# A change to a kernel

A Trainium2 kernel in raw Bass. Each change is traced through the code before it is run; then its result is given, and at the end why.

## The inputs

From the reference program:

~~~python
kernel_name = 'mk_hybrid_d1_jaxref_r8_b96e72'
~~~

The reference program's inputs, by name, type and shape:

~~~text
L0_attn_a_input_data: float32 [16, 256, 128]
L0_attn_a_qk: float32 [128, 128]
L0_attn_a_ov: float32 [128, 128]
L0_attn_b_ln1_g: float32 [128]
L0_attn_b_ln1_b: float32 [128]
L0_attn_b_w_in: float32 [128, 512]
L0_attn_b_w_conv: float32 [256, 4]
L0_attn_b_b_conv: float32 [256]
L0_attn_b_w_xproj: float32 [256, 96]
L0_attn_b_w_dt: float32 [64, 256]
L0_attn_b_b_dt: float32 [256]
L0_attn_b_A_log: float32 [256, 16]
L0_attn_b_Dp: float32 [256]
L0_attn_b_w_out: float32 [256, 128]
L0_attn_b_ln2_g: float32 [128]
L0_attn_b_ln2_b: float32 [128]
L0_attn_b_w_ff1: float32 [128, 512]
L0_attn_b_b_ff1: float32 [512]
L0_attn_b_w_ff2: float32 [512, 128]
L0_attn_b_b_ff2: float32 [128]
L0_ffn_Wg: float32 [128, 8]
L0_ffn_W1: float32 [8, 128, 256]
L0_ffn_W2: float32 [8, 256, 128]
~~~

## The kernel

This version passes the check below. Parts that the changes do not touch are left out, as marked.

~~~python
from contextlib import ExitStack
import concourse.bass as bass
from concourse import mybir
P = 128
ALU = mybir.AluOpType
ACT = mybir.ActivationFunctionType
AX = mybir.AxisListType.X
F32 = mybir.dt.float32
BF16 = mybir.dt.bfloat16
I32 = mybir.dt.int32
EPS = 1e-5
MASKED = -1e30
TOP_BIT = 29
class Chain:
    def __init__(self, eng, sem):
        self.eng, self.sem = eng, sem
        self.base, self.i, self.per, self.trips, self.k = 0, None, 0, 0, 0
    def loop(self, i, per, trips):
        self.base += self.k
        self.i, self.per, self.trips, self.k = i, per, trips, 0
# ... lines 21 to 24 left out
    def step(self, ins):
        ins.then_inc(self.sem, 1)
        self.k += 1
    def wait(self):
        at = self.base + self.k
        self.eng.wait_ge(self.sem, at if self.i is None else self.i * self.per + at)
    def link(self, ins):
        self.step(ins)
        self.wait()
def hybrid_kernel(nc, x_in, qk, ov, ln1_g, ln1_b, w_in, w_conv, b_conv, w_xproj, w_dt, b_dt, A_log, Dp, w_out,
                  ln2_g, ln2_b, w_ff1, b_ff1, w_ff2, b_ff2, Wg, W1, W2, out, routed_in, routed_out):
    B, S, D = x_in.shape
    T = B * S
    NT = T // P
    E = Wg.shape[1]
    F = W1.shape[2]
    FC = F // P
    CAP = max(1, T // E)
    RT = (T + E * (P - 1)) // P
    DI, TAPS = w_conv.shape
    NB = DI // P
    N = A_log.shape[1]
    R = w_dt.shape[0]
    FF = w_ff1.shape[1]
    FFC = FF // P
    G = 512
    NG = T // G
    GT = G // P
    GB = G // S
    PAD = TAPS - 1
    SP_ = S + PAD
    BC3 = 3 * 2 * N
    assert NT * E == 256 and RT % 3 == 0 and BC3 == 96 and S == 2 * P
    with ExitStack() as ctx:
        def sb(name, shape, dt=F32):
            return ctx.enter_context(nc.sbuf_tensor(name, shape, dt))
        def sem(name):
            return ctx.enter_context(nc.semaphore(name))
        bank = [ctx.enter_context(nc.psum_tensor(f"bank{k}", [P, 512], F32)) for k in range(4)]
        decay_ps = ctx.enter_context(nc.psum_tensor("decay_ps", [P, 2, NB, G], F32))
        bank += [decay_ps[:, s, b, :] for s in range(2) for b in range(NB)]
        bank = [b[:, :] for b in bank]
        X = sb("X", [P, NT, D])
# ... lines 68 to 71 left out
        delta, du, xm, zs = r_delta, r_du, r_xm, r_zs
        W1s = r_du[:, 0, 0:E * F].rearrange("p (e f) -> p e f", e=E)
# ... lines 74 to 76 left out
        XA = r_delta[:, 0, :].rearrange("p (j d) -> p j d", j=NT)
# ... lines 78 to 84 left out
        def carve(at, *shape):
            n = 1
            for k in shape:
                n *= k
            names = " ".join("abcd"[:len(shape)])
            v = work[:, at:at + n]
            if len(shape) > 1:
                v = v.rearrange(f"p ({names}) -> p {names}", **dict(zip("abcd", shape)))
            return v
        xn_a = carve(0, 2, 2, P)
        xT_a = carve(512, 2, S)
        uv_a = carve(1024, 2, 512)
        sc_a = carve(2048, 2, 384)
        pr_a = carve(2816, 2, 384)
        pT_a = carve(3584, 2, 384)
        xs = carve(0, 2, GT, P)
        xsT = carve(1024, 2, G)
        pe = carve(2048, E, NT)
        prob = carve(2304, E, NT)
        fA = carve(2560, E, NT)
        fB = carve(2816, E, NT)
        fC = carve(3072, E, NT)
        incl = carve(3328, E, NT)
        sel = carve(3584, E, NT)
        tl = carve(3840, NT)
        xin = carve(4096, 3, P)
        rxT = carve(4480, 3, P)
        rh = carve(0, 3, F)
# ... lines 113 to 123 stand in the diff
        C_bc = carve(5120, 2, G)
        hT = carve(2048, FFC, G)
        ygs = carve(2048, 2, NB, G)
        ident = sb("ident", [P, P])
        ones_b = sb("ones_b", [P, P], BF16)
        below_b = sb("below_b", [P, P], BF16)
        flag_b = sb("flag_b", [P, E, NT], BF16)
# ... lines 131 to 133 left out
        kk = sb("kk", [P, RT, E])
        etab = sb("etab", [P, RT], I32)
# ... lines 136 to 141 left out
        one_c = sb("one_c", [P, 1])
# ... lines 143 to 150 left out
        rs2 = sb("rs2", [P, NT])
        nmr2 = sb("nmr2", [P, NT])
# ... lines 153 to 156 left out
        g1, b1 = sb("g1", [P, 1]), sb("b1", [P, 1])
        g2, b2 = sb("g2", [P, 1]), sb("b2", [P, 1])
        win_s = sb("win_s", [P, 2 * DI])
        wfold = sb("wfold", [P, TAPS, DI])
        dBu = [dBu0, wfold[:, :, :].rearrange("p k c -> p (k c)").rearrange("p (b t) -> p b t", b=NB)]
        bconv_s = sb("bconv_s", [P, NB])
        wx_s = sb("wx_s", [P, NB, R + 2 * N])
        wbc3 = sb("wbc3", [P, NB, BC3])
        wdt_s = sb("wdt_s", [R, DI])
        bdt_s = sb("bdt_s", [P, NB])
# ... lines 167 to 176 left out
        bc_parts = sb("bc_parts", [BC3, T], BF16)
# ... lines 178 to 198 left out
        s_conv_ps = sem("s_conv_ps")
        class Turn:
            def __init__(self, tag):
                self.xs = sem(f"{tag}_xs")
                self.ps = sem(f"{tag}_ps")
                self.xT = sem(f"{tag}_xT")
        class Ffn:
            def __init__(self, l):
                self.turn = Turn(f"f{l}")
                self.copied = sem(f"f{l}_copied")
                self.logits = sem(f"f{l}_logits")
                self.shifted = sem(f"f{l}_shifted")
                self.exps = sem(f"f{l}_exps")
                self.flags = sem(f"f{l}_flags")
# ... lines 213 to 219 stand in the diff
                self.h = sem(f"f{l}_h")
                self.hT_ps = sem(f"f{l}_hT_ps")
# ... lines 222 to 234 stand in the diff
        m_bc = sem("m_bc")
        m_raw_ps = sem("m_raw_ps")
        m_raw = sem("m_raw")
        m_soft = sem("m_soft")
        m_delta = sem("m_delta")
        m_du = sem("m_du")
# ... lines 241 to 252 left out
        d_turn = Turn("d")
# ... lines 254 to 256 left out
        d_x = sem("d_x")
# ... lines 258 to 270 left out
        def apart(eng, semaphore, value):
            eng.wait_ge(semaphore, value)
            eng.sem_inc(s_passed, 1)
# ... lines 274 to 276 left out
        def _(sp):
            for q in range(4):
                a, b = q * NT // 4, (q + 1) * NT // 4
                sp.dma_start(X[:, a:b, :], x_tiles[:, a:b, :]).then_inc(s_x, 16)
            sp.dma_start(qk_s[:, :], qk).then_inc(s_attn_w, 16)
            sp.dma_start(ov_s[:, :], ov).then_inc(s_attn_w, 16)
            def experts(n):
                sp.dma_start(W1s, W1.rearrange("e d f -> d e f")).then_inc(s_experts[n], 16)
                for c in range(FC):
                    sp.dma_start(W2s[:, :, c, :], W2[:, c * P:(c + 1) * P, :].rearrange("e p d -> p e d")).then_inc(
                        s_experts[n], 16)
            experts(0)
            def ld(dst, src):
                sp.dma_start(dst, src).then_inc(s_weights, 16)
            with nc.allow_non_contiguous_dma(reason="small weights"):
                ld(Wg_s[:, :], Wg)
                for v, w in ((g1, ln1_g), (b1, ln1_b), (g2, ln2_g), (b2, ln2_b)):
# ... lines 294 to 296 left out
                ld(bconv_s[:, :], b_conv.rearrange("(b p) -> p b", p=P))
                ld(wx_s[:, :, :], w_xproj.rearrange("(b p) r -> p b r", p=P))
                ld(wdt_s[:, :], w_dt)
                ld(bdt_s[:, :], b_dt.rearrange("(b p) -> p b", p=P))
                ld(Aneg[:, :, :], A_log.rearrange("(b p) n -> p b n", p=P))
                ld(Dp_s[:, :], Dp.rearrange("(b p) -> p b", p=P))
                ld(wout_s[:, :, :], w_out.rearrange("(b p) d -> p b d", p=P))
                ld(wff1_s[:, :], w_ff1)
                ld(bff1_s[:, :], b_ff1.rearrange("(c p) -> p c", p=P))
                ld(wff2_s[:, :, :], w_ff2.rearrange("(c p) d -> p c d", p=P))
                ld(bff2_s[0:1, :], b_ff2.rearrange("(a d) -> a d", a=1))
            sp.wait_ge(s_zeros, 1)
# ... lines 309 to 333 stand in the diff
            routed_tiles(ffn[1])
            for q in range(4):
                a, b = q * NT // 4, (q + 1) * NT // 4
                sp.wait_ge(ffn[1].added, q + 1)
                sp.dma_start(out_tiles[:, a:b, :], X[:, a:b, :]).then_inc(s_out, 16)
            sp.wait_ge(s_out, 64)
        @block.gpsimd
        def _(pool):
            ch = Chain(pool, g_chain)
            pool.memset(Y[:, 0, :], 0.0).then_inc(s_zeros, 1)
            ch.step(pool.memset(ident[:, :], 0.0))
            ch.step(pool.memset(below_b[:, :], 1.0))
            ch.step(pool.memset(mask[:, :], 0.0))
            ch.step(pool.memset(resets[:, :, :], 1.0))
            ch.step(pool.memset(pick[:, :, :], 0.0))
            ch.step(pool.memset(ones_b[:, :], 1.0))
            ch.step(pool.memset(ones_row[:, :], 1.0))
            ch.step(pool.memset(one_c[:, :], 1.0))
            ch.step(pool.iota(em8[:, :, :], [[1, E], [0, NT]], base=-E, channel_multiplier=0,
# ... lines 353 to 355 left out
            ch.step(pool.affine_select(out=ident[:, :], in_=ident[:, :], compare_op=ALU.not_equal, fill=1.0, base=0,
                                       pattern=[[-1, P]], channel_multiplier=1))
            ch.step(pool.affine_select(out=below_b[:, :], in_=below_b[:, :], compare_op=ALU.is_gt, fill=0.0, base=0,
                                       pattern=[[1, P]], channel_multiplier=-1))
            ch.step(pool.affine_select(out=mask[:, P:S], in_=mask[:, P:S], compare_op=ALU.is_ge, fill=MASKED, base=0,
                                       pattern=[[-1, P]], channel_multiplier=1))
            ch.step(pool.memset(resets[:, :, 0:1], 0.0))
            for part in range(3):
                ch.link(pool.affine_select(out=pick[:, :, :], in_=pick[:, :, :], compare_op=ALU.not_equal, fill=1.0,
                                           base=-2 * N * part, pattern=[[-1, 2 * N], [0, P]], channel_multiplier=1))
            pool.sem_inc(s_const, 1)
            pool.sem_inc(c_hC, 2)
            def routed(f):
                pool.wait_ge(f.routed, 1)
                pool.wait_ge(s_routed_clear, 16)
                pool.wait_ge(f.copied, NG + 2)
                for j in range(NT):
# ... lines 373 to 389 stand in the diff
                    pool.wait_ge(c_h, g * N + (n + 3))
                    pool.wait_ge(c_C_sb, g * N + (n + 1))
                    pool.tensor_tensor(h[:, n % 4], h[:, n % 4], col(C_bc[:, s]).broadcast_to([P, NB, G]),
                                       ALU.mult).then_inc(c_hC, 1)
            routed(ffn[1])
        @block.scalar
        def _(act):
            ch = Chain(act, a_chain)
            A = nc.scalar.activation
            act.wait_ge(s_const, 1)
            act.preload_act_table(ACT.Exp)
            with act.Fori(0, B // 2) as i:
                for s in range(2):
                    act.wait_ge(a_uv_ps, i * 2 + (s + 1))
                    A(uv_a[:, s], bank[2 + s], ACT.Copy).then_inc(a_uv, 1)
                for s in range(2):
                    act.wait_ge(a_max, i * 4 + (2 * s + 2))
                    A(pr_a[:, s, 0:P], sc_a[:, s, 0:P], ACT.Exp, scale=-1.0, bias=nmax[:, s, 0:1],
                      accum_out=psum_e[:, s, 0:1])
                    A(pr_a[:, s, P:P + S], sc_a[:, s, P:P + S], ACT.Exp, scale=-1.0, bias=nmax[:, s, 1:2],
                      accum_out=psum_e[:, s, 1:2]).then_inc(a_exp, 1)
            def route_ffn(f):
                act.sem_inc(f.copied, 2)
                with act.Fori(0, NG // 2) as i:
                    for s in range(2):
                        apart(act, f.turn.xs, i * 2 + (s + 1))
                        A(XN[:, bass.ds(i * (2 * GT) + s * GT, GT), :], xs[:, s], ACT.Copy).then_inc(f.copied, 1)
                act.wait_ge(f.shifted, 1)
                A(pe, pe, ACT.Exp).then_inc(f.exps, 1)
                act.preload_act_table(ACT.Gelu)
# ... lines 420 to 447 stand in the diff
                for n in range(N):
                    s = n % 2
                    apart(act, c_h, g * N + (n + 1))
                    for b in range(NB):
                        d = delta[:, b, bass.ds(g * G, G)].rearrange("p (q t) -> p q t", q=GB)[:, :, 1:S]
                        o = decay_ps[:, s, b, :].rearrange("p (q t) -> p q t", q=GB)[:, :, 1:S]
                        last = A(o, d, ACT.Exp, scale=Aneg[:, b, n:n + 1])
                    last.then_inc(c_decay, 1)
                    act.wait_ge(c_C, g * N + (n + 1))
                    act.wait_ge(c_hC, g * N + (n + 1))
                    A(C_bc[:, s], bank[3], ACT.Copy).then_inc(c_C_sb, 1)
            with act.Fori(0, NG // 2) as i:
                for s in range(2):
                    if s == 0:
                        act.wait_ge(c_gated, NG + 1)
                    apart(act, p_xa, i * 2 + (s + 1))
                    A(ygs[:, s], xm[:, :, bass.ds(i * (2 * G) + s * G, G)], ACT.Copy).then_inc(p_yg, 1)
            act.preload_act_table(ACT.Gelu_apprx_tanh)
            with act.Fori(0, NG) as g:
                for c in range(FFC):
                    act.wait_ge(d_h_ps, g * FFC + (c + 1))
                    A(hT[:, c], bank[2 + c], ACT.Gelu_apprx_tanh, bias=bff1_s[:, c:c + 1]).then_inc(d_h, 1)
            route_ffn(ffn[1])
        @block.vector
        def _(dve):
# ... lines 473 to 495 left out
            def all_stats(tile):
# ... lines 497 to 502 left out
                ch.wait()
            def normed(dst, src, j, r, m):
                return V.tensor_scalar(dst, src[:, bass.ds(j, 1), :].rearrange("p a d -> p (a d)"),
                                       r[:, bass.ds(j, 1)], m[:, bass.ds(j, 1)], ALU.mult, ALU.add)
# ... lines 507 to 510 left out
            with dve.Fori(0, B // 2) as i:
# ... lines 512 to 515 left out
                for s in range(2):
                    dve.wait_ge(a_xT_ps, i * 2 + (s + 1))
                    V.tensor_copy(xT_a[:, s], bank[s][:, 0:S]).then_inc(a_xT, 1)
                for s in range(2):
                    apart(dve, a_sc_ps, i * 2 + (s + 1))
                    V.tensor_tensor_reduce(sc_a[:, s, 0:P], bank[4 + s][:, 0:P], mask[:, P:S], -1.0 / D ** 0.5,
                                           3e38, ALU.add, ALU.min, nmax[:, s, 0:1]).then_inc(a_max, 1)
                    V.tensor_tensor_reduce(sc_a[:, s, P:P + S], bank[4 + s][:, P:P + S], mask[:, :], -1.0 / D ** 0.5,
                                           3e38, ALU.add, ALU.min, nmax[:, s, 1:2]).then_inc(a_max, 1)
# ... lines 525 to 528 left out
                for s in range(2):
# ... lines 530 to 532 left out
                    for k in range(2):
                        xt = X[:, bass.ds(i * 4 + (2 * s + k), 1), :].rearrange("p a d -> p (a d)")
# ... lines 535 to 538 left out
            ch.wait()
            def turned(turn, src, r, m, done, copied=None):
                with dve.Fori(0, NG // 2) as i:
                    for s in range(2):
                        if copied is not None:
                            dve.wait_ge(copied, i * 2 + (s + 1))
                        for q in range(GT):
                            last = normed(xs[:, s, q, :], src, i * (2 * GT) + (s * GT + q), r, m)
                        last.then_inc(turn.xs, 1)
                    for s in range(2):
                        dve.wait_ge(turn.ps, i * 2 + (s + 1))
                        done(i, s).then_inc(turn.xT, 1)
            def route_ffn(f, last_layer):
# ... lines 552 to 555 left out
                dve.wait_ge(f.logits, 2 * (NG // 2))
                ch.link(V.tensor_reduce(tl, by_tile(logits), AX, ALU.max))
                V.tensor_tensor(pe, logits, over_experts(tl), ALU.subtract).then_inc(f.shifted, 1)
# ... lines 559 to 563 left out
                for k in range(TOP_BIT, -1, -1):
                    ch.link(V.tensor_tensor(flag_b[:, :, :], prob, over_tiles(cand[:, :].bitcast(F32)), ALU.is_ge))
                    with nc.allow_low_precision(reason="counts up to 32 are exact"):
                        V.tensor_reduce(cnt_b[:, :], flag_b[:, :, :], AX, ALU.add).then_inc(f.flags, 1)
# ... lines 568 to 575 left out
                with nc.allow_low_precision(reason="counts up to 32 are exact"):
                    V.tensor_reduce(cnt_b[:, :], above, AX, ALU.add).then_inc(f.flags, 1)
# ... lines 578 to 603 left out
                ch.link(V.tensor_tensor(fB, fB, em8[:, :, :], ALU.mult))
# ... lines 605 to 608 left out
                ch.link(V.tensor_scalar(e8i[:, :], incl[:, :, NT - 1], float(P - 1), None, ALU.add))
                ch.link(V.tensor_scalar(e8i[:, :], e8i[:, :], P.bit_length() - 1, None, ALU.logical_shift_right))
                ch.step(V.memset(e8[:, 2], 1.0))
                ch.link(V.tensor_copy(e8[:, 1], e8i[:, :]))
                ch.link(V.tensor_tensor_scan(e8[:, 3], e8[:, 2], e8[:, 1], 0.0, ALU.mult, ALU.add))
                ch.link(V.tensor_tensor(e8[:, 4], e8[:, 3], e8[:, 1], ALU.subtract))
                ch.link(V.tensor_scalar(e8[:, 5], e8[:, 4], float(P), None, ALU.mult))
                ch.link(V.tensor_tensor(fC, fC, over_tiles(e8[:, 5]), ALU.add))
                ch.link(V.tensor_tensor(fC, fC, fA, ALU.mult))
                ch.link(V.tensor_reduce(pos_f[:, :], by_tile(fC), AX, ALU.add))
                ch.link(V.tensor_tensor(kcmp[:, :, :], col(e8[:, 3]).broadcast_to([P, RT, E]), kk[:, :, :], ALU.is_le))
# ... lines 620 to 636 stand in the diff
                        xt = X[:, bass.ds(j, 1), :].rearrange("p a d -> p (a d)")
                        last = V.scalar_tensor_tensor(out=xt, in0=Y[:, bass.ds(j, 1), :].rearrange("p a d -> p (a d)"),
                                                      scalar=gate[:, bass.ds(j, 1)], in1=xt, op0=ALU.mult,
                                                      op1=ALU.add)
                        ch.loop(j - q * (NT // 4), 1, NT // 4)
                        ch.step(last)
                    ch.end()
                    ch.wait()
                    V.memset(t32[:, 0:1], 0.0).then_inc(f.added, 1)
            route_ffn(ffn[0], False)
            all_stats(X)
            norm_factors()
            ch.link(V.tensor_scalar(var4[:, :], var4[:, :], 0.25, None, ALU.mult))
            ch.link(V.tensor_tensor(var4[:, :], var4[:, :], rs[:, :], ALU.mult))
            ch.link(V.tensor_tensor(var4[:, :], var4[:, :], rs[:, :], ALU.mult))
            ch.link(V.tensor_scalar(vv[:, :], var4[:, :], 1.0, EPS, ALU.mult, ALU.add))
            rsqrt(vv, rs2)
            ch.link(V.tensor_tensor(rs2[:, :], rs2[:, :], rs[:, :], ALU.mult))
            ch.link(V.scalar_tensor_tensor(out=nmr2[:, :], in0=mean2[:, :], scalar=-0.5, in1=rs2[:, :],
                                           op0=ALU.mult, op1=ALU.mult))
            dve.wait_ge(s_weights, 16 * (N_WEIGHTS - 1))
            for k in range(TAPS):
                if k % 2 == 0:
                    dve.wait_ge(s_conv_ps, k // 2 + 1)
                V.tensor_tensor(wfold[:, k, :], win_s[:, 0:DI], bank[6 + k // 2][:, (k % 2) * DI:(k % 2 + 1) * DI],
                                ALU.mult).then_inc(s_weights_prep, 1)
            for b in range(NB):
                for c in range(3):
                    V.tensor_copy(wbc3[:, b, c * 2 * N:(c + 1) * 2 * N], wx_s[:, b, R:R + 2 * N]).then_inc(
                        s_weights_prep, 1)
# ... lines 667 to 697 stand in the diff
            dve.wait_ge(c_h, 1)
            dve.sem_inc(c_h, 1)
            dve.sem_inc(c_dBu, 1)
            dve.sem_inc(c_gated, 1)
            dve.wait_ge(m_du, NG)
            def times_B(g, n):
                m = g * N + n
                dve.wait_ge(c_h, m + 1)
                dve.wait_ge(c_B, m + 1)
                V.tensor_tensor(dBu[n % 2], du[:, :, tokens_of(g, n)], col(bank[2]).broadcast_to([P, NB, G]),
                                ALU.mult).then_inc(c_dBu, 1)
            def scan(g, n):
                m = g * N + n
# ... lines 711 to 713 left out
                V.tensor_tensor_scan(h[:, n % 4].rearrange("p b t -> p (b t)"),
                                     decay_ps[:, n % 2].rearrange("p b t -> p (b t)"),
                                     dBu[n % 2].rearrange("p b t -> p (b t)"), 0.0, ALU.mult, ALU.add).then_inc(c_h, 1)
            def gated(g):
                dve.wait_ge(c_y, g * N + (N + 4))
                at = tokens_of(g, 0)
# ... lines 720 to 731 left out
            for n in range(2, N):
                if n + 1 < N:
                    times_B(NG - 1, n + 1)
                scan(NG - 1, n)
            gated(NG - 1)
            with dve.Fori(0, NG // 2) as i:
                ch.loop(i, 2 * GT, NG // 2)
                for s in range(2):
                    for q in range(GT):
                        j = i * (2 * GT) + (s * GT + q)
                        ch.step(normed(XA[:, bass.ds(j, 1), :].rearrange("p a d -> p (a d)"), X, j, rs, nmr))
                    ch.wait()
                    dve.wait_ge(p_out_ps, i * 2 + (s + 1))
                    xa = XA[:, bass.ds(i * (2 * GT) + s * GT, GT), :]
                    V.tensor_tensor(xa, xa, bank[s].rearrange("p (q d) -> p q d", q=GT), ALU.add).then_inc(p_xa, 1)
            ch.end()
# ... lines 748 to 767 stand in the diff
            mm, tr = nc.tensor.matmul, nc.tensor.transpose
            pe_.wait_ge(s_const, 1)
            pe_.wait_ge(s_attn_w, 32)
            with pe_.Fori(0, B // 2) as i:
                for s in range(2):
                    pe_.wait_ge(a_xn, i * 2 + (s + 1))
                    for k in range(2):
                        last = tr(bank[s][:, k * P:(k + 1) * P], xn_a[:, s, k, :], ident[:, :])
                    last.then_inc(a_xT_ps, 1)
                for s in range(2):
                    pe_.wait_ge(a_xT, i * 2 + (s + 1))
                    mm(bank[2 + s][:, 0:S], qk_s[:, :], xT_a[:, s], start=True, stop=True)
                    for k in range(2):
                        last = mm(bank[2 + s][:, S + k * P:S + (k + 1) * P], xT_a[:, s, k * P:(k + 1) * P],
# ... lines 782 to 801 left out
            def turned(turn, then):
                with pe_.Fori(0, NG // 2) as i:
                    for s in range(2):
                        pe_.wait_ge(turn.xs, i * 2 + (s + 1))
                        for q in range(GT):
                            last = tr(bank[s][:, q * P:(q + 1) * P], xs[:, s, q, :], ident[:, :])
                        last.then_inc(turn.ps, 1)
                    for s in range(2):
                        pe_.wait_ge(turn.xT, i * 2 + (s + 1))
                        then(i, s)
            def route_ffn(f, n):
                def logits(i, s):
                    for q in range(GT):
                        j = i * (2 * GT) + (s * GT + q)
                        o = bank[2][:, 0:E * NT].rearrange("p (e j) -> p e j", e=E)[:, :, bass.ds(j, 1)]
                        last = mm(o.rearrange("p e a -> p (e a)"), xsT[:, s, q * P:(q + 1) * P], Wg_s[:, :],
                                  start=True, stop=True)
                    last.then_inc(f.logits, 1)
                turned(f.turn, logits)
                def count():
                    return mm(bank[3][:, 0:E], ones_b[:, :], cnt_b[:, :], start=True, stop=True)
                for k in range(TOP_BIT + 2):
                    pe_.wait_ge(f.flags, k + 1)
                    count().then_inc(f.counts, 1)
                flags = flag_b[:, :, :].rearrange("p e j -> p (e j)")
                for n_flags in (32, 33):
                    pe_.wait_ge(f.flags, n_flags)
                    mm(bank[0][:, 0:E * NT], below_b[:, :], flags, start=True, stop=True)
# ... lines 830 to 858 stand in the diff
                          start=True, stop=True)
# ... lines 860 to 893 stand in the diff
                mm(bank[2], pick[:, n % N, :], bc_parts[:, tokens_of(g, n)], start=True, stop=True).then_inc(c_B, 1)
            def pick_C(g, n):
                if n > 0:
                    pe_.wait_ge(c_C_sb, g * N + n)
                mm(bank[3], pick[:, N + n % N, :], bc_parts[:, tokens_of(g, n)], start=True, stop=True).then_inc(
                    c_C, 1)
            def sum_state(g, n):
                if n == 0:
                    pe_.wait_ge(c_gated, g + 1)
                    for b in range(NB):
                        mm(bank[b], diagD[:, b, :], xm[:, b, tokens_of(g, 0)], start=True, stop=False)
                pe_.wait_ge(c_hC, g * N + (n + 3))
                for b in range(NB):
                    last = mm(bank[b], ident[:, :], h[:, n % 4, b, :], start=False, stop=(n == N - 1))
# ... lines 908 to 914 left out
            with pe_.Fori(0, NG - 1) as g:
                for n in range(2, N + 2):
# ... lines 917 to 919 left out
            for n in range(2, N + 2):
                sum_state(NG - 1, n - 2)
                if n + 2 < N:
                    pick_B(NG - 1, n + 2)
                if n + 1 < N:
                    pick_C(NG - 1, n + 1)
            for s in range(2):
                pe_.sem_inc(p_xa, 1)
            with pe_.Fori(0, NG // 2) as i:
                for s in range(2):
                    pe_.wait_ge(p_yg, i * 2 + (s + 1))
                    for q in range(GT):
                        for b in range(NB):
# ... lines 933 to 954 stand in the diff
        "L0_attn_b_b_dt", "L0_attn_b_A_log", "L0_attn_b_Dp", "L0_attn_b_w_out", "L0_attn_b_ln2_g",
        "L0_attn_b_ln2_b", "L0_attn_b_w_ff1", "L0_attn_b_b_ff1", "L0_attn_b_w_ff2", "L0_attn_b_b_ff2",
        "L0_ffn_Wg", "L0_ffn_W1", "L0_ffn_W2"]
def kernel(**inputs):
    import numpy as _np
    import concourse.bacc as _bacc
# ... lines 961 to 970 left out
    rows = (tokens + experts * (P - 1)) // P * P
    args.append(nc.dram_tensor("out_0", shape, _mybir.dt.float32, kind="ExternalOutput").ap())
    for name in ("routed_in", "routed_out"):
        args.append(nc.dram_tensor(name, (rows, shape[2]), _mybir.dt.float32, kind="Internal").ap())
# ... lines 975 to 977 left out
~~~

## The check

Each version is built for the chip and then run in the instruction-level simulator with its race detector on. The run must end, and the outputs must be finite and agree with the reference within bounds. A version can fail by a data race, a semaphore race, a deadlock, NaN or inf, wrong values, a read of memory that it has not written, or a refusal by the build. The simulator fills memory that was never written with NaN and refuses most reads of bytes that still belong to an earlier tile.

## Change 1, to the kernel above

~~~diff
--- before.py
+++ after.py
@@ -113,11 +113,10 @@
         rhT = carve(768, 3, F)
         ry = carve(1536, 3, P)
         dtT = carve(0, 2, G)
-        bcr = carve(1024, 2, G)
-        sx = carve(2048, NB, G)
-        ab = carve(3072, NB, G)
-        ex = carve(4096, NB, G)
-        bc_hi = carve(5120, G // 2).bitcast(BF16)[0:BC3]
+        bcr = carve(1024, 1, G)
+        bc_hi = carve(1536, G // 2).bitcast(BF16)[0:BC3]
+        pos_part = carve(1792, 2, NB, G)
+        ln_part = carve(3840, 2, NB, G)
         xaT = carve(2048, B, SP_)
         h = carve(0, 4, NB, G)
         dBu0 = carve(4096, NB, G)
@@ -213,7 +212,7 @@
                 self.counts = sem(f"f{l}_counts")
                 self.routed = sem(f"f{l}_routed")
                 self.scattered = sem(f"f{l}_scattered")
-                self.loaded = [sem(f"f{l}_loaded{s}") for s in range(3)]
+                self.loaded = sem(f"f{l}_loaded")
                 self.x_ps = sem(f"f{l}_x_ps")
                 self.x = sem(f"f{l}_x")
                 self.h_ps = sem(f"f{l}_h_ps")
@@ -222,13 +221,15 @@
                 self.hT = sem(f"f{l}_hT")
                 self.y_ps = sem(f"f{l}_y_ps")
                 self.y = sem(f"f{l}_y")
-                self.stored = [sem(f"f{l}_stored{s}") for s in range(3)]
+                self.stored = sem(f"f{l}_stored")
                 self.gathered = [sem(f"f{l}_gathered{q}") for q in range(4)]
                 self.added = sem(f"f{l}_added")
         ffn = [Ffn(0), Ffn(1)]
         m_turn = Turn("m")
         m_xc_ps = sem("m_xc_ps")
-        m_silu = sem("m_silu")
+        m_xc = sem("m_xc")
+        m_z_ps = sem("m_z_ps")
+        m_z = sem("m_z")
         m_dt_ps = sem("m_dt_ps")
         m_dt = sem("m_dt")
         m_bc_ps = sem("m_bc_ps")
@@ -309,25 +310,21 @@
             sp.dma_start(routed_in.rearrange("(k p) d -> p k d", p=P),
                          col(Y[:, 0, :]).broadcast_to([P, RT, D])).then_inc(s_routed_clear, 16)
             def routed_tiles(f):
-                def load(i, s):
-                    sp.wait_ge(f.x_ps, i * 3 + (s + 1))
-                    sp.dma_start(xin[:, s, :], routed_in[bass.ds(i * (3 * P) + s * P, P), :]).then_inc(
-                        f.loaded[s], 16)
-                def store(i, s):
-                    sp.wait_ge(f.y, i * 3 + (s + 1))
-                    sp.dma_start(routed_out[bass.ds(i * (3 * P) + s * P, P), :], ry[:, s, :]).then_inc(
-                        f.stored[s], 16)
+                def rows(r, i):
+                    return r[bass.ds(i * (3 * P), 3 * P), :].rearrange("(k p) d -> p k d", p=P)
+                def load(i):
+                    sp.dma_start(xin, rows(routed_in, i)).then_inc(f.loaded, 16)
+                def store(i):
+                    sp.wait_ge(f.y, i + 2)
+                    sp.dma_start(rows(routed_out, i), ry).then_inc(f.stored, 16)
                 sp.wait_ge(f.scattered, 16 * NT)
-                for s in range(3):
-                    sp.sem_inc(f.stored[s], 16)
-                    load(0, s)
+                sp.sem_inc(f.stored, 16)
+                load(0)
                 with sp.Fori(0, RT // 3 - 1) as i:
-                    for s in range(3):
-                        load(i + 1, s)
-                    for s in range(3):
-                        store(i, s)
-                for s in range(3):
-                    store(RT // 3 - 1, s)
+                    sp.wait_ge(f.x_ps, i + 1)
+                    load(i + 1)
+                    store(i)
+                store(RT // 3 - 1)
             routed_tiles(ffn[0])
             sp.wait_ge(c_gated, NG + 1)
             experts(1)
@@ -373,17 +370,19 @@
                     pool.indirect_dma_start(out=routed_in, out_offset=bass.IndirectOffsetOnAxis(
                         ap=pos[:, j:j + 1], axis=0), in_=XN[:, j, :], in_offset=None,
                         bounds_check=RT * P - 1).then_inc(f.scattered, 16)
-                for s in range(3):
-                    pool.wait_ge(f.stored[s], 16 * (RT // 3 + 1))
+                pool.wait_ge(f.stored, 16 * (RT // 3 + 1))
                 for j in range(NT):
                     pool.indirect_dma_start(out=Y[:, j, :], out_offset=None, in_=routed_out,
                                             in_offset=bass.IndirectOffsetOnAxis(ap=pos[:, j:j + 1], axis=0),
                                             bounds_check=RT * P - 1).then_inc(f.gathered[j * 4 // NT], 16)
             routed(ffn[0])
-            with pool.Fori(0, NG) as g:
-                pool.wait_ge(m_delta, g + 1)
-                pool.tensor_tensor(du[:, :, bass.ds(g * G, G)], delta[:, :, bass.ds(g * G, G)],
-                                   xm[:, :, bass.ds(g * G, G)], ALU.mult).then_inc(m_du, 1)
+            with pool.Fori(0, NG // 2) as i:
+                for s in range(2):
+                    at = bass.ds(i * (2 * G) + s * G, G)
+                    pool.wait_ge(m_soft, i * 2 + (s + 1))
+                    pool.tensor_tensor(delta[:, :, at], pos_part[:, s], ln_part[:, s], ALU.add).then_inc(m_delta, 1)
+                    pool.wait_ge(m_delta, i * 2 + (s + 3))
+                    pool.tensor_tensor(du[:, :, at], delta[:, :, at], xm[:, :, at], ALU.mult).then_inc(m_du, 1)
             with pool.Fori(0, NG) as g:
                 for n in range(N):
                     s = n % 2
@@ -420,28 +419,37 @@
                 with act.Fori(0, RT // 3) as i:
                     for s in range(3):
                         act.wait_ge(f.h_ps, i * 3 + (s + 1))
-                        A(rh[:, s], bank[3 + s][:, 0:F], ACT.Gelu).then_inc(f.h, 1)
+                        A(rh[:, s], bank[s][:, 0:F], ACT.Gelu).then_inc(f.h, 1)
             route_ffn(ffn[0])
             act.wait_ge(s_weights, 16 * (N_WEIGHTS - 1))
             ch.link(A(Aneg[:, :, :], Aneg[:, :, :], ACT.Exp))
             ch.link(A(Aneg[:, :, :], Aneg[:, :, :], ACT.Copy, scale=-1.0))
             act.preload_act_table(ACT.Silu)
+            with act.Fori(0, NG) as g:
+                at = bass.ds(g * G, G)
+                apart(act, m_xc_ps, g + 1)
+                for b in range(NB):
+                    last = A(xm[:, b, at], bank[2 + b], ACT.Silu, bias=bconv_s[:, b:b + 1])
+                last.then_inc(m_xc, 1)
+                apart(act, m_z_ps, g + 1)
+                for b in range(NB):
+                    last = A(zs[:, b, at], bank[4 + b], ACT.Silu)
+                last.then_inc(m_z, 1)
+            act.preload_act_table_set("natural_log_exp_and_others")
+            act.sem_inc(m_delta, 2)
             with act.Fori(0, NG // 2) as i:
-                for s in range(2):
-                    at = bass.ds(i * (2 * G) + s * G, G)
-                    apart(act, m_xc_ps, i * 2 + (s + 1))
+                ch.loop(i, 2 * (NB + 1), NG // 2)
+                for s in range(2):
+                    apart(act, m_delta, i * 2 + (s + 1))
+                    act.wait_ge(m_raw_ps, i * 2 + (s + 1))
                     for b in range(NB):
-                        A(xm[:, b, at], bank[2 + b], ACT.Silu, bias=bconv_s[:, b:b + 1])
+                        ch.step(A(ln_part[:, s, b], bank[4 + 2 * s + b], ACT.Abs, bias=bdt_s[:, b:b + 1]))
                     for b in range(NB):
-                        last = A(zs[:, b, at], bank[4 + b], ACT.Silu)
-                    last.then_inc(m_silu, 1)
-            act.preload_act_table_set("natural_log_exp_and_others")
-            with act.Fori(0, NG) as g:
-                ch.loop(g, 2, NG)
-                act.wait_ge(m_raw, g + 1)
-                ch.link(A(ab, sx, ACT.Abs))
-                ch.link(A(ex, ab, ACT.Exp, scale=-1.0))
-                A(ab, ex, ACT.Ln, bias=one_c[:, 0:1]).then_inc(m_soft, 1)
+                        last = A(pos_part[:, s, b], bank[4 + 2 * s + b], ACT.Relu, bias=bdt_s[:, b:b + 1])
+                    last.then_inc(m_raw, 1)
+                    ch.wait()
+                    ch.link(A(ln_part[:, s], ln_part[:, s], ACT.Exp, scale=-1.0))
+                    A(ln_part[:, s], ln_part[:, s], ACT.Ln, bias=one_c[:, 0:1]).then_inc(m_soft, 1)
             ch.end()
             act.wait_ge(m_du, NG)
             with act.Fori(0, NG) as g:
@@ -620,17 +628,22 @@
                 ch.link(V.tensor_reduce(ktab[:, :], kcmp[:, :, :], AX, ALU.add))
                 ch.link(V.tensor_scalar(etab[:, :], ktab[:, :], float(E - 1), None, ALU.min))
                 V.tensor_copy(pos[:, :], pos_f[:, :]).then_inc(f.routed, 1)
-                with dve.Fori(0, RT // 3) as i:
-                    for s in range(3):
-                        dve.wait_ge(f.x_ps, i * 3 + (s + 4))
-                        V.tensor_copy(rxT[:, s], bank[s][:, 0:P]).then_inc(f.x, 1)
+                def turned_tiles(i):
+                    dve.wait_ge(f.x_ps, i + 1)
+                    V.tensor_copy(rxT, bank[6][:, 0:3 * P].rearrange("p (s t) -> p s t", s=3)).then_inc(f.x, 1)
+                def tiles(i, more):
+                    if more:
+                        turned_tiles(i + 1)
                     for s in range(3):
                         dve.wait_ge(f.hT_ps, i * 3 + (s + 1))
-                        V.tensor_copy(rhT[:, s], bank[s][:, 0:F]).then_inc(f.hT, 1)
-                    for s in range(3):
-                        dve.wait_ge(f.y_ps, i * 3 + (s + 1))
-                        dve.wait_ge(f.stored[s], i * 16 + 16)
-                        V.tensor_copy(ry[:, s], bank[3 + s][:, 0:P]).then_inc(f.y, 1)
+                        V.tensor_copy(rhT[:, s], bank[3 + s][:, 0:F]).then_inc(f.hT, 1)
+                    dve.wait_ge(f.stored, i * 16 + 16)
+                    dve.wait_ge(f.y_ps, i + 1)
+                    V.tensor_copy(ry, bank[7][:, 0:3 * P].rearrange("p (s d) -> p s d", s=3)).then_inc(f.y, 1)
+                turned_tiles(0)
+                with dve.Fori(0, RT // 3 - 1) as i:
+                    tiles(i, True)
+                tiles(RT // 3 - 1, False)
                 for q in range(4):
                     dve.wait_ge(f.gathered[q], 16 * NT // 4)
                     with dve.Fori(q * NT // 4, (q + 1) * NT // 4) as j:
@@ -667,31 +680,31 @@
                 V.tensor_scalar(diagD[:, b, :], ident[:, :], Dp_s[:, b:b + 1], None, ALU.mult).then_inc(
                     s_weights_prep, 1)
             ch.link(V.memset(xaT[:, :, 0:PAD], 0.0))
-            def into_xaT(i, s):
-                return V.tensor_scalar(xaT[:, bass.ds(i * (2 * GB) + s * GB, GB), PAD:SP_],
-                                       bank[s].rearrange("p (q t) -> p q t", q=GB), g1[:, 0:1], b1[:, 0:1],
-                                       ALU.mult, ALU.add)
-            turned(m_turn, X, rs2, nmr2, into_xaT)
+            def normed_group(g):
+                for q in range(GT):
+                    last = normed(xs[:, 0, q, :], X, g * GT + q, rs2, nmr2)
+                last.then_inc(m_turn.xs, 1)
+                dve.wait_ge(m_turn.ps, g + 1)
+                V.tensor_scalar(xaT[:, bass.ds(g * GB, GB), PAD:SP_], bank[0].rearrange("p (q t) -> p q t", q=GB),
+                                g1[:, 0:1], b1[:, 0:1], ALU.mult, ALU.add).then_inc(m_turn.xT, 1)
             with dve.Fori(0, NG) as g:
-                dve.wait_ge(m_dt_ps, g + 1)
-                V.tensor_copy(dtT[0:R, 0], bank[0][0:R, :]).then_inc(m_dt, 1)
-                dve.wait_ge(m_bc_ps, g + 1)
-                at = bass.ds(g * G, G)
-                ch.loop(g, 6, NG)
-                ch.link(V.tensor_copy(bc_hi[:, :], bank[1][0:BC3, :]))
-                ch.step(V.tensor_copy(bc_parts[0:2 * N, at], bc_hi[0:2 * N, :]))
-                ch.link(V.tensor_tensor(bcr[0:BC3, 0], bank[1][0:BC3, :], bc_hi[:, :], ALU.subtract))
-                ch.link(V.tensor_copy(bc_hi[:, :], bcr[0:BC3, 0]))
-                ch.step(V.tensor_copy(bc_parts[2 * N:4 * N, at], bc_hi[2 * N:4 * N, :]))
-                ch.link(V.tensor_tensor(bcr[0:BC3, 1], bcr[0:BC3, 0], bc_hi[:, :], ALU.subtract))
-                V.tensor_copy(bc_parts[4 * N:6 * N, at], bcr[4 * N:6 * N, 1]).then_inc(m_bc, 1)
-                dve.wait_ge(m_raw_ps, g + 1)
-                for b in range(NB):
-                    last = V.tensor_scalar(sx[:, b], bank[2 + b], bdt_s[:, b:b + 1], None, ALU.add)
-                last.then_inc(m_raw, 1)
-                dve.wait_ge(m_soft, g + 1)
-                V.scalar_tensor_tensor(out=delta[:, :, at], in0=sx, scalar=0.0, in1=ab, op0=ALU.max,
-                                       op1=ALU.add).then_inc(m_delta, 1)
+                normed_group(g)
+            with dve.Fori(0, NG // 2) as i:
+                ch.loop(i, 2 * 6, NG // 2)
+                for s in range(2):
+                    dve.wait_ge(m_dt_ps, i * 2 + (s + 1))
+                    V.tensor_copy(dtT[0:R, s], bank[s][0:R, :]).then_inc(m_dt, 1)
+                    dve.wait_ge(m_bc_ps, i * 2 + (s + 1))
+                    at = bass.ds(i * (2 * G) + s * G, G)
+                    bc, rest = bank[2 + s][0:BC3, :], bcr[0:BC3, 0]
+                    ch.link(V.tensor_copy(bc_hi[:, :], bc))
+                    ch.step(V.tensor_copy(bc_parts[0:2 * N, at], bc_hi[0:2 * N, :]))
+                    ch.link(V.tensor_tensor(rest, bc, bc_hi[:, :], ALU.subtract))
+                    ch.link(V.tensor_copy(bc_hi[:, :], rest))
+                    ch.step(V.tensor_copy(bc_parts[2 * N:4 * N, at], bc_hi[2 * N:4 * N, :]))
+                    ch.link(V.tensor_tensor(rest, rest, bc_hi[:, :], ALU.subtract))
+                    V.tensor_copy(bc_parts[4 * N:6 * N, at], rest[4 * N:6 * N]).then_inc(m_bc, 1)
+                    dve.wait_ge(m_bc, i * 2 + (s + 3))
             ch.end()
             dve.wait_ge(m_soft, NG)
             V.memset(decay_ps[:, :, :, 0:G:S], 0.0).then_inc(c_h, 1)
@@ -748,20 +761,32 @@
             dve.wait_ge(p_xa, NG + 2)
             all_stats(XA)
             norm_factors()
-            with dve.Fori(0, NG) as g:
-                ch.loop(g, 1, NG)
+            def normed_group(g):
                 for q in range(GT):
                     last = normed(xs[:, 0, q, :], XA, g * GT + q, rs, nmr)
                 last.then_inc(d_turn.xs, 1)
+            def turned_group(g):
                 dve.wait_ge(d_turn.ps, g + 1)
                 V.tensor_scalar(xsT[:, 0], bank[0], g2[:, 0:1], b2[:, 0:1], ALU.mult, ALU.add).then_inc(
                     d_turn.xT, 1)
+            def dense_out(g, more):
+                if more:
+                    normed_group(g + 1)
                 xt, xa = X[:, bass.ds(g * GT, GT), :], XA[:, bass.ds(g * GT, GT), :]
-                ch.link(V.tensor_tensor(xt, xt, xa, ALU.add))
+                ch.step(V.tensor_tensor(xt, xt, xa, ALU.add))
+                if more:
+                    turned_group(g + 1)
+                ch.wait()
                 dve.wait_ge(d_y_ps, g + 1)
                 V.tensor_tensor(xt, xt, bank[1].rearrange("p (q d) -> p q d", q=GT), ALU.add).then_inc(d_x, 1)
+            normed_group(0)
+            turned_group(0)
+            with dve.Fori(0, NG - 1) as g:
+                ch.loop(g, 1, NG - 1)
+                dense_out(g, True)
             ch.end()
-            dve.wait_ge(d_x, NG)
+            dense_out(NG - 1, False)
+            dve.wait_ge(d_x, NG + 1)
             route_ffn(ffn[1], True)
         @block.tensor
         def _(pe_):
@@ -830,29 +855,38 @@
                     mm(bank[1][:, 0:E * NT], ones_b[:, :], flags, start=True, stop=True).then_inc(f.counts, 1)
                 pe_.wait_ge(f.routed, 1)
                 pe_.wait_ge(s_experts[n], 16 * (1 + FC))
-                pe_.sem_inc(f.x_ps, 3)
-                with pe_.Fori(0, RT // 3) as i:
+                pe_.sem_inc(f.y, 1)
+                def turned_tiles(i):
+                    pe_.wait_ge(f.loaded, i * 16 + 16)
                     for s in range(3):
-                        pe_.wait_ge(f.loaded[s], i * 16 + 16)
-                        tr(bank[s][:, 0:P], xin[:, s, :], ident[:, :]).then_inc(f.x_ps, 1)
+                        last = tr(bank[6][:, s * P:(s + 1) * P], xin[:, s, :], ident[:, :])
+                    last.then_inc(f.x_ps, 1)
+                def tiles(i, more):
                     who = [pe_.value_load(etab[0:1, bass.ds(i * 3 + s, 1)], min_val=0, max_val=E - 1)
                            for s in range(3)]
+                    pe_.wait_ge(f.x, i + 1)
                     for s in range(3):
-                        pe_.wait_ge(f.x, i * 3 + (s + 1))
-                        mm(bank[3 + s][:, 0:F], rxT[:, s], W1s[:, bass.ds(who[s], 1), :].rearrange("p a f -> p (a f)"),
+                        mm(bank[s][:, 0:F], rxT[:, s], W1s[:, bass.ds(who[s], 1), :].rearrange("p a f -> p (a f)"),
                            start=True, stop=True).then_inc(f.h_ps, 1)
+                    if more:
+                        turned_tiles(i + 1)
                     for s in range(3):
                         pe_.wait_ge(f.h, i * 3 + (s + 1))
                         for c in range(FC):
-                            last = tr(bank[s][:, c * P:(c + 1) * P], rh[:, s, c * P:(c + 1) * P], ident[:, :])
+                            last = tr(bank[3 + s][:, c * P:(c + 1) * P], rh[:, s, c * P:(c + 1) * P], ident[:, :])
                         last.then_inc(f.hT_ps, 1)
+                    pe_.wait_ge(f.y, i + 1)
                     for s in range(3):
                         pe_.wait_ge(f.hT, i * 3 + (s + 1))
                         for c in range(FC):
-                            last = mm(bank[3 + s][:, 0:P], rhT[:, s, c * P:(c + 1) * P],
+                            last = mm(bank[7][:, s * P:(s + 1) * P], rhT[:, s, c * P:(c + 1) * P],
                                       W2s[:, bass.ds(who[s], 1), c, :].rearrange("p a d -> p (a d)"),
                                       start=(c == 0), stop=(c == FC - 1))
-                        last.then_inc(f.y_ps, 1)
+                    last.then_inc(f.y_ps, 1)
+                turned_tiles(0)
+                with pe_.Fori(0, RT // 3 - 1) as i:
+                    tiles(i, True)
+                tiles(RT // 3 - 1, False)
             route_ffn(ffn[0], 0)
             for k in range(TAPS):
                 last = mm(bank[6 + k // 2][:, (k % 2) * DI:(k % 2 + 1) * DI], ones_row[0:1, :], wconv_row[0:1, k, :],
@@ -860,34 +894,64 @@
                 if k % 2:
                     last.then_inc(s_conv_ps, 1)
             pe_.wait_ge(s_weights_prep, TAPS + NB * 4)
-            def in_proj(i, s):
-                seqs = bass.ds(i * (2 * GB) + s * GB, GB)
+            def turned_group(turn, g):
+                pe_.wait_ge(turn.xs, g + 1)
+                for q in range(GT):
+                    last = tr(bank[0][:, q * P:(q + 1) * P], xs[:, 0, q, :], ident[:, :])
+                last.then_inc(turn.ps, 1)
+            pe_.sem_inc(m_xc, 1)
+            pe_.sem_inc(m_z, 1)
+            def in_proj(g, more):
+                seqs = bass.ds(g * GB, GB)
+                pe_.wait_ge(m_turn.xT, g + 1)
+                pe_.wait_ge(m_xc, g + 1)
                 for b in range(NB):
                     for k in range(TAPS):
-                        mm(bank[2 + b], wfold[:, k, b * P:(b + 1) * P], xaT[:, seqs, k:k + S],
-                           start=(k == 0), stop=(k == TAPS - 1))
-                if s == 0:
-                    pass
+                        last = mm(bank[2 + b], wfold[:, k, b * P:(b + 1) * P], xaT[:, seqs, k:k + S],
+                                  start=(k == 0), stop=(k == TAPS - 1))
+                last.then_inc(m_xc_ps, 1)
+                if more:
+                    turned_group(m_turn, g + 1)
+                pe_.wait_ge(m_z, g + 1)
                 for b in range(NB):
                     last = mm(bank[4 + b], win_s[:, DI + b * P:DI + (b + 1) * P], xaT[:, seqs, PAD:SP_],
                               start=True, stop=True)
-                last.then_inc(m_xc_ps, 1)
-                pe_.wait_ge(m_silu, i * 2 + (s + 1))
-            turned(m_turn, in_proj)
-            with pe_.Fori(0, NG) as g:
-                at = bass.ds(g * G, G)
-                for b in range(NB):
-                    last = mm(bank[0][0:R, :], wx_s[:, b, 0:R], xm[:, b, at], start=(b == 0), stop=(b == NB - 1))
-                last.then_inc(m_dt_ps, 1)
-                for b in range(NB):
-                    last = mm(bank[1][0:BC3, :], wbc3[:, b, :], xm[:, b, at], start=(b == 0), stop=(b == NB - 1))
-                last.then_inc(m_bc_ps, 1)
-                pe_.wait_ge(m_dt, g + 1)
-                for b in range(NB):
-                    last = mm(bank[2 + b], wdt_s[:, b * P:(b + 1) * P], dtT[0:R, 0], start=True, stop=True)
-                last.then_inc(m_raw_ps, 1)
-                pe_.wait_ge(m_bc, g + 1)
-                pe_.wait_ge(m_raw, g + 1)
+                last.then_inc(m_z_ps, 1)
+            turned_group(m_turn, 0)
+            with pe_.Fori(0, NG - 1) as g:
+                in_proj(g, True)
+            in_proj(NG - 1, False)
+            pe_.wait_ge(m_xc, NG + 1)
+            pe_.wait_ge(m_z, NG + 1)
+            pe_.sem_inc(m_bc, 2)
+            pe_.sem_inc(m_raw, 2)
+            with pe_.Fori(0, NG // 2) as i:
+                def to_dt(s):
+                    at = bass.ds(i * (2 * G) + s * G, G)
+                    for b in range(NB):
+                        last = mm(bank[s][0:R, :], wx_s[:, b, 0:R], xm[:, b, at], start=(b == 0), stop=(b == NB - 1))
+                    last.then_inc(m_dt_ps, 1)
+                def to_bc(s):
+                    at = bass.ds(i * (2 * G) + s * G, G)
+                    pe_.wait_ge(m_bc, i * 2 + (s + 1))
+                    for b in range(NB):
+                        last = mm(bank[2 + s][0:BC3, :], wbc3[:, b, :], xm[:, b, at], start=(b == 0),
+                                  stop=(b == NB - 1))
+                    last.then_inc(m_bc_ps, 1)
+                def to_raw(s):
+                    pe_.wait_ge(m_dt, i * 2 + (s + 1))
+                    pe_.wait_ge(m_raw, i * 2 + (s + 1))
+                    for b in range(NB):
+                        last = mm(bank[4 + 2 * s + b], wdt_s[:, b * P:(b + 1) * P], dtT[0:R, s], start=True,
+                                  stop=True)
+                    last.then_inc(m_raw_ps, 1)
+                to_dt(0)
+                to_bc(0)
+                to_dt(1)
+                to_raw(0)
+                to_bc(1)
+                to_raw(1)
+            pe_.wait_ge(m_bc, NG + 2)
             pe_.sem_inc(c_y, 4)
             def pick_B(g, n):
                 pe_.wait_ge(c_dBu, g * N + (n + 1))
@@ -933,22 +997,26 @@
                             last = mm(bank[s][:, q * P:(q + 1) * P], ygs[:, s, b, q * P:(q + 1) * P], wout_s[:, b, :],
                                       start=(b == 0), stop=(b == NB - 1))
                     last.then_inc(p_out_ps, 1)
-            with pe_.Fori(0, NG) as g:
-                pe_.wait_ge(d_turn.xs, g + 1)
-                for q in range(GT):
-                    last = tr(bank[0][:, q * P:(q + 1) * P], xs[:, 0, q, :], ident[:, :])
-                last.then_inc(d_turn.ps, 1)
+            pe_.sem_inc(d_x, 1)
+            def dense(g, more):
                 pe_.wait_ge(d_turn.xT, g + 1)
                 for c in range(FFC):
                     mm(bank[2 + c], wff1_s[:, c * P:(c + 1) * P], xsT[:, 0], start=True,
                        stop=True).then_inc(d_h_ps, 1)
+                if more:
+                    turned_group(d_turn, g + 1)
                 pe_.wait_ge(d_h, g * FFC + FFC)
+                pe_.wait_ge(d_x, g + 1)
                 for q in range(GT):
                     mm(bank[1][:, q * P:(q + 1) * P], ones_row[0:1, :], bff2_s[0:1, :], start=True, stop=False)
                     for c in range(FFC):
                         last = mm(bank[1][:, q * P:(q + 1) * P], hT[:, c, q * P:(q + 1) * P], wff2_s[:, c, :],
                                   start=False, stop=(c == FFC - 1))
                 last.then_inc(d_y_ps, 1)
+            turned_group(d_turn, 0)
+            with pe_.Fori(0, NG - 1) as g:
+                dense(g, True)
+            dense(NG - 1, False)
             route_ffn(ffn[1], 1)
 _INS = ["L0_attn_a_input_data", "L0_attn_a_qk", "L0_attn_a_ov", "L0_attn_b_ln1_g", "L0_attn_b_ln1_b",
         "L0_attn_b_w_in", "L0_attn_b_w_conv", "L0_attn_b_b_conv", "L0_attn_b_w_xproj", "L0_attn_b_w_dt",
~~~

### Trace

1. Hunks in order.
 - Carves: `bcr` 1024..1536, `bc_hi` 1536..1792, `pos_part` 1792..3840, `ln_part` 3840..5888; `sx`, `ab`, `ex` go.
 - Semaphores: `loaded` and `stored` become single; `m_silu` becomes `m_xc`, `m_z_ps`, `m_z`.
 - SP: one DMA of three routed tiles for load and for store.
 - Pool: one `f.stored` wait; Pool now forms `delta` and `du`.
 - ACT: expert Gelu reads `bank[s]`; separate Silu passes; softplus split into `ln_part`, `pos_part`.
 - DVE: expert tiles pipelined through banks 6 (x) and 7 (y); mixer groups through `xs[:, 0]` and bank 0; dt/B/C double-buffered; dense loop pipelined.
 - PE: the matching sides of all of these.

2. Shapes. `NT * E == 256` with counts up to 32 suggests NT=32, E=8, T=4096. Then RT=(4096+1016)//128=39, so there are 13 trips of three tiles, and NG=8. BC3=96 gives N=16. Eight banks in `bank` (4 + 2*NB) gives NB=2. `rhT` at 768 after `rh` at 0 gives F=256, FC=2. `xaT` runs past 2048+16*256=6144, so `ln_part` ending at 5888 stays inside `work`.

3. Does the SP/PE/DVE expert loop deadlock? SP does `sem_inc(f.stored,16)`, then load(0). PE `turned_tiles(0)` waits `loaded>=16` and gives x_ps=1. DVE copies `rxT`, f.x=1. PE tiles(0) waits f.x>=1, does the h matmuls, then `turned_tiles(1)` needs loaded>=32. SP issued load(1) on x_ps>=1, so it arrives. SP store(0) waits f.y>=2, that is PE's one plus DVE's first copy. Middle trip i=6: store(6) needs f.y>=8; DVE's y copy needs stored>=112, which is the initial 16 plus six stores. Last trip 12: DVE needs stored>=208=16+12*16, met by store(11). Pool's 16*14=224 equals 16+13*16. No cycle.

4. Can the single DMA semaphores be met by a mixture of increments? load(i+1) is issued after x_ps>=i+1, which PE raises after loaded>=16(i+1), so one load is in flight. store(i) needs y(i), which DVE writes only after stored>=16(i+1), so store(i-1) has landed. The Trainium skill's DMA page warns about two in-flight DMAs sharing a semaphore; here there is only one per semaphore.

5. Expert buffers. `xin` is overwritten after the transposes (x_ps). `rxT` for i+1 is written after x_ps>=i+2, which PE issues after the h matmuls of i. `rhT` for i+1 comes after y_ps>=i+1. Banks 0..2 are rewritten after PE's f.h waits of the previous trip, banks 3..5 after its f.hT waits. Bank 6 for tile i+1 follows `f.x>=i+1`. All ordered inside the loop.

6. Bank 7 inside the loop: PE does `pe_.wait_ge(f.y, i + 1)` before the y matmuls. At i=0 its own increment meets it. At i=6 it needs 7, so six DVE copies have finished. At i=12 it needs 13, so copy 11 has finished. Ordered inside the loop, but the wait looks only at the previous trip's copy.

7. Who orders bank 7 after the last trip? PE ends `tiles(12, False)` with `last.then_inc(f.y_ps, 1)`, and nothing follows in `route_ffn`. The next printed lines are `route_ffn(ffn[0], 0)` and `for k in range(TAPS): last = mm(bank[6 + k // 2]...`, with no wait between them, and the loop body has only `if k % 2: last.then_inc(s_conv_ps, 1)`. With TAPS taps, k=2 and k=3 write bank 7. DVE meanwhile, for trip 12, waits stored>=208 and y_ps>=13 and then runs `V.tensor_copy(ry, bank[7][:, 0:3 * P]...)`, raising f.y to 14. PE never waits for f.y>=14 before the tap matmuls.

8. Could another wait already imply that copy? The copy cannot start before y_ps=13, which is raised by PE's very last expert matmul. Therefore any PE wait ahead of that matmul precedes the copy and cannot cover it. After that matmul PE has no wait until `pe_.wait_ge(s_weights_prep, TAPS + NB * 4)`, which stands after the tap loop. The taps k=0,1 on bank 6 are safe, because f.x>=13 was awaited in tiles(12).

9. Is the removed arrangement relevant? Previously the y matmuls went to `bank[3 + s]` and the taps to 6 and 7, so the missing wait was harmless. The move to bank 7 makes the same bytes shared: taps k=2,3 cover columns 0..511 (DI=256), while the DVE read covers 0..383. The Trainium skill's PSUM page says a TensorE write and a VectorE access to one bank and quadrant at once is an error that the hardware does not arbitrate. DVE may also be held by store(11)'s completion, so the taps may replace the y result before it is read. Either way the accesses are unordered.

10. Mixer in_proj: PE rewrites bank 0 for g+1 after `m_turn.xT>=g+1`, and DVE rewrites `xs[:, 0]` after `m_turn.ps`. Banks 2,3 are guarded by m_xc>=g+1 (PE's own 1 plus ACT's), banks 4,5 by m_z. After the loop m_xc and m_z >=9 cover all eight ACT groups. Closed.

11. Softplus: PE's to_raw(s) on banks 4+2s waits m_raw>=2i+s+1 with a start of 2, so trip 1 needs ACT's read from trip 0. ACT rewrites `ln_part[:, s]` after m_delta>=2i+s+1, also started at 2, so Pool has finished two groups back. `pos_part` overlaps `xaT`, but m_raw_ps rises after all in_proj matmuls. Pool's m_delta>=2i+s+3 covers its own add before `du`. Pool touches only SBUF.

12. bc path: `bcr` and `bc_hi` are rewritten by the next group only after m_bc>=2i+s+3 (DVE's own finish), and banks 2+s after PE's m_bc wait. Bank s for dt is rewritten two groups later, after PE waited m_dt. Closed.

13. Dense: bank 0 of g+1 follows xT>=g+1; bank 1 follows d_x>=g+1; `xsT` for g+1 is written after d_turn.ps>=g+2, which follows the ff1 matmuls in PE order. `dense_out` waits d_x>=9 at the end. Closed.

14. Weighing: the loops, counts and mixer pipelines hold. The one open place is bank 7 at the seam between layer 0's expert loop and the tap matmuls: no schedule has an edge from DVE's last y copy to those writes. Corrupted values would follow, but the unordered PSUM access is met first. The forecast is a data race.

Verdict before the run: it fails with a data race (chance of passing: 4 in 100).

### Result

The version failed with a data race.

~~~text
PsumBankConflict: PSUM bank conflict (core 0): DVE READ(decay_ps) and the earlier PE WRITE(decay_ps) both use PSUM bank 7, partitions 0-31, and nothing orders them: the earlier instruction is PE instruction #545 and engine DVE is only synchronized with PE instructions through #541.
Prior Instruction I-4702 :  PE Matmult out=[dt.float32@decay_ps_set+1792:[[2048, 128], [1, 256]]] in=[dt.float32@r_delta_set+5376:[[8192, 1], [1, 256]], dt.float32@ones_row_set:[[128, 1], [1, 128]]] start_tensor_calc=True stop_tensor_calc=True tile_size=(32, 128) tile_position=(0, 0)  update:S[s_conv_ps]++1
Current Instruction I-2177 : DVE TensorCopy wait:S[f0_y_ps]>=13 out=[dt.float32@work_set+1536:[[6192, 128], [1, 384]]] in=[dt.float32@decay_ps_set+1536:[[2048, 128], [1, 384]]]  update:S[f0_y]++1
~~~

## Trying a fix

Steps 7 and 8 found this. PE instruction #545 writes 256 columns from 1792, bank 7 column 256, so it is tap k=3; the DVE copy reads 384 columns from 1536 into `ry` after `f0_y_ps` 13. Its `f0_y` increment, the fourteenth, needs a PE wait.

~~~diff
--- before.py
+++ after.py
@@ -889,4 +889,5 @@
                 tiles(RT // 3 - 1, False)
             route_ffn(ffn[0], 0)
+            pe_.wait_ge(ffn[0].y, RT // 3 + 1)
             for k in range(TAPS):
                 last = mm(bank[6 + k // 2][:, (k % 2) * DI:(k % 2 + 1) * DI], ones_row[0:1, :], wconv_row[0:1, k, :],
~~~

The new wait asks for 14: PE's initial 1 and DVE's 13 copies, so it stands after the last read of bank 7 and before every tap matmul. DVE's last copy needs only `y_ps` 13 and `stored` 208, neither of which depends on the taps, so no cycle arises. Layer 1 has no taps after it. The remaining risk is a second fault hidden behind this one, in the mixer or dense pipelines or in left-out lines; the printed waits there appear closed. Chance of passing: 85 in 100.

The patched version passed the check.

The run confirms that no second fault lay behind this one in the simulator; it was not run on a chip. The patch cures the fault: a wait for 14 on PE puts all 13 y copies before the taps. It gives up the overlap of the last copy with the k=0 and k=1 taps on bank 6, which were safe already. Inside the tap loop, ahead of k=2, would also do.

## Why change 1 failed

The deciding rule comes from the message and the Trainium skill's PSUM page: accesses of two engines to one bank and quadrant must be ordered. Before the change y went to `bank[3 + s]`, and no expert bank was 6 or 7, so the taps shared nothing with it. By that page a chip does not arbitrate, raises `PSUM_COLLISION` and can return wrong data.

The trace in hindsight. The forecast was right, and by the true cause. Steps 7 and 8 decided it. One detail of step 13 is off: the wait for `d_x` at 9 stands after the call `dense_out(NG - 1, False)`, not inside `dense_out`; its finding holds.

Step 2 took NT=32 and E=8 as a suggestion from "counts up to 32". The message supports the sizes: the wait for 13 on `f0_y_ps` is the trip count, and the `work` row of 6192 is 2048+16*259.

Steps 10 to 13 named no second fault, and the patched version, which differs from the failing one only by the wait, agrees for the simulator.

To carry over. When a pipelined loop's result moves to another PSUM bank, check the code after the loop in which another engine than the reader uses that bank. Here the loop's wait covers only the previous trip's read, so the last trip's read must be ordered before that code by some later wait, either one already there or a new one.
